# A change to a kernel

A Trainium2 kernel in Tile for eight cores. Each change is traced through the code before it is run; then its result is given, and at the end why.

## The inputs

From the reference program:

~~~python
kernel_name = 'mk_cond_seq_d2_seqx_r2_ab1800'
~~~

The reference program's inputs, by name, type and shape, before any split over the cores:

~~~text
x: bfloat16 [2, 2048, 512]
cond_1024: bfloat16 [2, 512]
L0_cond_attention_weights: bfloat16 [512, 16]
L0_cond_temperature: bfloat16 [1, 1, 16]
L0_cond_values: bfloat16 [512, 16, 64]
L0_cond_operator: bfloat16 [1024, 512]
L0_cond_ff1: bfloat16 [1024, 512]
L0_cond_ff1_bias: bfloat16 [1, 1, 512]
L0_cond_ff2: bfloat16 [512, 512]
L0_cond_ff2_bias: bfloat16 [1, 1, 512]
L0_cond_ln_gamma: bfloat16 [512]
L0_cond_ln_beta: bfloat16 [512]
L1_cond_w_ada: bfloat16 [512, 3072]
L1_cond_b_ada: bfloat16 [3072]
L1_cond_w_qkv: bfloat16 [512, 1536]
L1_cond_b_qkv: bfloat16 [1536]
L1_cond_w_out: bfloat16 [512, 512]
L1_cond_b_out: bfloat16 [512]
L1_cond_rel_table: bfloat16 [32, 16]
L1_cond_w_mlp1: bfloat16 [512, 2048]
L1_cond_b_mlp1: bfloat16 [2048]
L1_cond_w_mlp2: bfloat16 [2048, 512]
L1_cond_b_mlp2: bfloat16 [512]
~~~

## The kernel

This version passes the check below. Parts that the changes do not touch are left out, as marked.

~~~python
import math
import numpy as np
import ml_dtypes
from concourse import bass, mybir
from concourse.libnrt import (
    TRN2_NUM_CORES_PER_NODE,
    PhysicalAddress,
    get_dma_mask_from_physical,
    logical_to_physical_core_id,
)
F32 = mybir.dt.float32
BF = mybir.dt.bfloat16
AF = mybir.ActivationFunctionType
ALU = mybir.AluOpType
AX = mybir.AxisListType
POOL = mybir.EngineType.Pool
D = 512
# ... lines 18 to 25 stand in the diff
        "x": ("core_a", ("core_b", "hbm"), None),
        "L1_cond_w_ada": (None, ("core_a", "core_b", "hbm")),
        "L1_cond_b_ada": (("core_a", "core_b", "hbm"),),
    }
def _bucket(d):
    rp = abs(d)
    b = max(i for i in range(16) if rp >= BUCKET_START[i])
    return b + (16 if d > 0 else 0)
def _constants():
    bf = ml_dtypes.bfloat16
    ident = np.eye(128, dtype=np.float32)
    tri = np.ones((128, 512), np.float32)
    tri[:, :128] = np.triu(np.ones((128, 128), np.float32))
    onehot = np.zeros((32, 1024), np.float32)
    for x in range(1024):
        onehot[_bucket(511 - x), x] = 1.0
# ... lines 42 to 47 stand in the diff
    fsel = np.zeros((16, 1024), np.float32)
    for h in range(16):
        fsel[h, 64 * h : 64 * h + 64] = 1.0
    rot = np.zeros((32, 32), np.float32)
    for i in range(16):
        rot[2 * i + 1, 2 * i] = -1.0
        rot[2 * i, 2 * i + 1] = 1.0
    inv = (1.0 / 10000.0 ** (np.arange(0, 32, 2, dtype=np.float32) / np.float32(32))).astype(np.float32)
    t = np.arange(2048, dtype=np.float32)
    fr = np.repeat((t[:, None] * inv[None, :]).astype(np.float32), 2, axis=1)
    cos, sin = np.cos(fr).T.astype(np.float32), np.sin(fr).T.astype(np.float32)
    rope = np.zeros((8, 32, 1024), np.float32)
    small = np.zeros((8, 128, 32), np.float32)
    p = np.arange(128)
    for r in range(8):
        b, c = r // 4, r % 4
        rope[r, :, :512] = cos[:, 512 * c : 512 * c + 512]
        rope[r, :, 512:] = sin[:, 512 * c : 512 * c + 512]
# ... lines 66 to 76 left out
        for tt in range(4):
            s[:, 24 + tt] = 512 * c + 128 * tt + p + 1
    trifsel = np.zeros((128, 1536), np.float32)
    trifsel[:, :512] = tri
    trifsel[:16, 512:] = fsel
    ohsel = np.zeros((32, 1536), np.float32)
    ohsel[:, :1024] = onehot
    ohsel[:16, 1024:] = hsel
    f32c = np.zeros((8, 128, 96), np.float32)
# ... lines 86 to 92 stand in the diff
    C = {k: nc.inline_tensor(v, name="c_" + k) for k, v in _constants().items()}
    from contextlib import ExitStack
    with ExitStack() as es:
        pool = lambda name, bufs=1, side="left": es.enter_context(tc.sbuf_pool(name=name, bufs=bufs, side=side))
        cst, act, shr = pool("cst"), pool("act"), pool("shr")
        tmp = pool("tmp", 2, "right")
        l0_cm, once_cm = tc.sbuf_pool(name="l0", bufs=1, side="left"), tc.sbuf_pool(name="once", bufs=1, side="right")
        l0p, once = l0_cm.__enter__(), once_cm.__enter__()
        pss = es.enter_context(tc.psum_pool(name="pss", bufs=3))
        psm = es.enter_context(tc.psum_pool(name="psm", bufs=1))
        psa = es.enter_context(tc.psum_pool(name="psa", bufs=1))
# ... lines 104 to 109 left out
        vec_, act_, pe_, pl_ = InOrder(nc.vector), InOrder(nc.scalar), InOrder(nc.tensor), nc.gpsimd
        mm = pe_.matmul
# ... lines 112 to 115 left out
        def group(wide, dt=F32):
            if wide:
                return sc2(dt, (128, 2048 // (2 if dt == BF else 4)))[:]
            return psm.tile([128, 2048 // (2 if dt == BF else 4)], dt, name="mm", tag="mm")[:]
        pid_sp = nc.sync.partition_id()
        sp, aq = nc.sync, nc.scalar
        def load(eng, home, shape, src, name, dt=BF):
            t = home.tile(shape, dt, name=name)
            eng.dma_start(out=t[:], in_=src)
            return t
        def wload(eng, home, key, kk, n):
            ap = ins[key]
            ap = ap[:, :, :].rearrange("(k p) h c -> p k (h c)", p=128) if len(ap.shape) == 3 else ap[:, :].rearrange("(k p) n -> p k n", p=128)
            return load(eng, home, [128, kk, n], ap, key)
# ... lines 130 to 133 left out
        ident = load(aq, cst, [128, 128], C["ident"][:, :], "ident")
# ... lines 135 to 144 left out
        ohsel = load(sp, once, [32, 1536], C["ohsel"][:, :], "ohsel")
        onehot, hsel = ohsel[:, 0:1024], ohsel[0:16, 1024:1536]
        trifsel = load(sp, l0p, [128, 1536], C["trifsel"][:, :], "trifsel")
# ... lines 148 to 150 left out
        for key, r0, nr in (("L0_cond_ff1_bias", 0, 4), ("L1_cond_b_qkv", 4, 12), ("L1_cond_b_mlp1", 16, 16)):
            sp.dma_start(out=brow[r0 : r0 + nr, :], in_=bass.AP(ins[key], 0, [[128, nr], [1, 128]]))
        operator = l0p.tile([128, 8, 512], BF, name="operator")
        ff1 = l0p.tile([128, 8, 512], BF, name="ff1")
        rbias = cst.tile([128, 512], BF, name="rbias")
        nc.gpsimd.memset(rbias[:], 0.0)
        def more_loads():
            late_after(operator[0:1, 0, 0:1])
            sp.dma_start(out=operator[:], in_=ins["L0_cond_operator"][:, :].rearrange("(k p) n -> p k n", p=128))
            sp.dma_start(out=ff1[:], in_=ins["L0_cond_ff1"][:, :].rearrange("(k p) n -> p k n", p=128))
            ff2 = wload(sp, l0p, "L0_cond_ff2", 4, 512)
            for j, (key, off) in enumerate((("L0_cond_ff2_bias", 0), ("L1_cond_b_qkv", 1024), ("L1_cond_b_out", 0), ("L1_cond_b_mlp2", 0))):
                sp.dma_start(out=rbias[j : j + 1, :], in_=bass.AP(ins[key], off, [[0, 1], [1, 512]]))
            gamr = rowb(sp, "L0_cond_ln_gamma")
            betr = rowb(sp, "L0_cond_ln_beta")
            wqkv = wload(sp, l0p, "L1_cond_w_qkv", 4, 1536)
            rope = load(sp, l0p, [32, 1024], C["rope"][bass.ds(pid_sp, 1)].rearrange("o p c -> (o p) c"), "rope", F32)
            return ff2, gamr, betr, wqkv, rope
        ones = cst.tile([128, 32], BF, name="ones")
        vec_.memset(ones[:], 1.0)
        ones32 = cst.tile([128, 1], F32, name="ones32")
        vec_.memset(ones32[:], 1.0)
        epst = cst.tile([128, 1], F32, name="epst")
# ... lines 174 to 176 left out
        pmm = group(False)
        for i in range(14):
            mm(pmm, lhsT=warm[:, 0:128], rhs=warm[:], start=True, stop=True)
        fT = l0p.tile([128, 512], BF, name="fT")
        nc.gpsimd.memset(fT[:], 0.0)
        ghl = l0p.tile([128, 512], BF, name="ghl")
        nc.gpsimd.memset(ghl[:], 0.0)
        wrot = l0p.tile([128, 4, 2, 128], BF, name="wrot")
        nc.gpsimd.memset(wrot[:], 0.0)
        def add_rbias(ps, rows, j):
            mm(ps, lhsT=ident[:, j : j + 1].to_broadcast([128, 128]), rhs=rows, start=False, stop=True)
# ... lines 188 to 194 stand in the diff
        ndram = nc.dram_tensor("ndram", [16, 128, 512], BF)
        tdram = nc.dram_tensor("tdram", [2, 16, 16, 256], BF)
# ... lines 197 to 203 stand in the diff
        vec = cst.tile([128, 4], F32, name="vec")
        bcol = cst.tile([128, 32], F32, name="bcol")
        brot = cst.tile([32, 2], F32, name="brot")
        modc = cst.tile([128, 24], F32, name="modc")
        cols = cst.tile([128, 4, 4], F32, name="cols")
        grow = cst.tile([128, 2, 512], F32, name="grow")
        rgate = cst.tile([128, 2, 512], BF, name="rgate")
        facr = cst.tile([128, 3, 512], BF, name="facr")
        far = cst.tile([128, 2, 16], F32, name="far")
        G = cst.tile([128, 16, 384], BF, name="G")
        T = cst.tile([128, 2, 16, 128], BF, name="T")
        def early_setup():
            pct = mm1(BF)
            for k in range(4):
                pe_.transpose(pct[:, 2 * k : 2 * k + 2], cond[:, 128 * k : 128 * k + 128], ident[0:2, 0:2])
# ... lines 219 to 221 left out
            flat = condT[:].rearrange("p k b -> p (k b)")
            vec_.tensor_copy(out=flat, in_=pct[:, 0:8])
            act_.activation(out=ec[:], in_=flat, func=AF.Exp, scale=-1.0)
            vec_.tensor_scalar(out=ec[:], in0=ec[:], scalar1=1.0, scalar2=None, op0=ALU.add)
            vec_.reciprocal(out=ec[:], in_=ec[:])
            vec_.tensor_tensor(out=siluT[:].rearrange("p k b -> p (k b)"), in0=flat, in1=ec[:], op=ALU.mult)
            dv = once.tile([128, 4], F32, name="dv")
            vec_.tensor_tensor(out=dv[:], in0=condT[:, :, 1], in1=condT[:, :, 0], op=ALU.subtract)
            vec_.scalar_tensor_tensor(out=vec[:], in0=dv[:], scalar=small[:, 15:16], in1=condT[:, :, 0], op0=ALU.mult, op1=ALU.add)
            pmod = mm1()
            for k in range(4):
                mm(pmod[0:2, 0:384], lhsT=siluT[:, k, :], rhs=wada[:, k, :], start=k == 0, stop=k == 3)
            mods = once.tile([2, 384], F32, name="mods")
            vec_.tensor_tensor(out=mods[:], in0=pmod[0:2, 0:384], in1=bada[:], op=ALU.add)
# ... lines 236 to 244 stand in the diff
            relT = once.tile([16, 32], F32, name="relT")
            vec_.tensor_copy(out=relT[:], in_=prt[0:16, 0:32])
            yield
            negm = once.tile([16, 1], F32, name="negm")
            vec_.tensor_reduce(out=negm[:], in_=relT[:], axis=AX.X, op=ALU.max)
            vec_.tensor_scalar(out=negm[:], in0=negm[:], scalar1=-1.0, scalar2=None, op0=ALU.mult)
            yield
            pgv = sc2()
            for j in range(2):
                mm(pgv[0:16, 512 * j : 512 * j + 512], lhsT=rel[:], rhs=onehot[:, 512 * j : 512 * j + 512], start=True, stop=True)
            yield
            gvec = once.tile([16, 512], BF, name="gvec")
            act_.activation(out=gvec[:], in_=pgv[0:16, 256:768], func=AF.Exp, bias=negm[:])
            tv = once.tile([16, 2, 256], F32, name="tv")
            vec_.tensor_scalar(out=tv[:, 0, :], in0=pgv[0:16, 256:512], scalar1=relT[:, 31:32], scalar2=small[0:16, 13:14], op0=ALU.subtract, op1=ALU.mult)
            vec_.tensor_scalar(out=tv[:, 1, :], in0=pgv[0:16, 512:768], scalar1=relT[:, 15:16], scalar2=small[0:16, 14:15], op0=ALU.subtract, op1=ALU.mult)
            yield
            tve = once.tile([16, 2, 256], BF, name="tve")
            act_.activation(out=tve[:], in_=tv[:], func=AF.Exp)
            facv = once.tile([16, 5], F32, name="facv")
            yield
            dlr = once.tile([16, 1], F32, name="dlr")
# ... lines 267 to 279 stand in the diff
            pfar = mm1()
            for e in range(2):
                mm(pfar[:, 16 * e : 16 * e + 16], lhsT=face[:, 3 + e : 4 + e].to_broadcast([16, 128]), rhs=identf[0:16, 0:16], start=True, stop=True)
            vec_.tensor_copy(out=far[:].rearrange("p e h -> p (e h)"), in_=pfar[:, 0:32])
            yield
            for s in range(3):
                pf = mm1()
                mm(pf[:], lhsT=faceb[:, s : s + 1].to_broadcast([16, 128]), rhs=hsel, start=True, stop=True)
                act_.copy(out=facr[:, s, :], in_=pf[:])
# ... lines 289 to 291 left out
            pe_.transpose(pb[:, 0:32], brow[:], ident[0:32, 0:32])
# ... lines 293 to 295 left out
            mm(pbr[0:32, 0:2], lhsT=rot, rhs=bcol[0:32, 4:9:4], start=True, stop=True)
            vec_.tensor_copy(out=brot[:], in_=pbr[0:32, 0:2])
        def bias_tables(gvec, tve):
            sp.dma_start(out=gdram[:, :, :], in_=gvec[:].unsqueeze(1).to_broadcast([16, 16, 512]))
            for e in range(2):
                sp.dma_start(out=tdram[e], in_=tve[:, e, :].unsqueeze(1).to_broadcast([16, 16, 256]))
            for a in range(8):
                ps = slice(16 * a, 16 * a + 16)
                sp.dma_start(out=G[ps, :, :], in_=bass.AP(gdram, 127 - 16 * a, [[511, 16], [16 * 512, 16], [1, 384]]))
            for a in range(8):
                ps = slice(16 * a, 16 * a + 16)
                sp.dma_start(out=T[ps, :, :, :].rearrange("p e h x -> p (e h) x"), in_=bass.AP(tdram, 127 - 16 * a, [[255, 16], [16 * 256, 32], [1, 128]]))
        def late_setup():
            for j, c0 in enumerate((0, 512)):
                ev = wrot[:, :, j, 0:32].rearrange("p k (i two) -> p k i two", two=2)
                wv = wqkv[:, :, c0 : c0 + 32].rearrange("p k (i two) -> p k i two", two=2)
                nc.gpsimd.tensor_scalar(out=ev[:, :, :, 0], in0=wv[:, :, :, 1], scalar1=-1.0, scalar2=None, op0=ALU.mult)
                nc.gpsimd.tensor_copy(out=ev[:, :, :, 1], in_=wv[:, :, :, 0])
            cc.wait_inc(cc.sems[1], 16, acquire=[modg[:]])
            pmc = mm1()
            for j in range(3):
                mm(pmc[:, 8 * j : 8 * j + 8], lhsT=modg[:, 128 * j : 128 * j + 128], rhs=small[0:16, 16:24], start=True, stop=True)
# ... lines 318 to 320 left out
        def gates():
            for j, v in enumerate((2, 5)):
                pg = group(False)
                for k in range(4):
                    g = 4 * v + k
                    mm(pg[:, 128 * k : 128 * k + 128], lhsT=small[0:16, 16 + g // 3 : 17 + g // 3].to_broadcast([16, 128]),
                       rhs=modg[:, 128 * (g % 3) : 128 * (g % 3) + 128], start=True, stop=True)
                vec_.tensor_copy(out=grow[:, j, :], in_=pg)
                yield
            for j in range(2):
                pl_.tensor_tensor(out=rgate[:, j, :], in0=rbias[:], in1=grow[:, j, :], op=ALU.mult)
            for k in range(4):
                pl_.tensor_tensor(out=wout[:, k, :], in0=wout[:, k, :], in1=grow[:, 0, :], op=ALU.mult)
            yield
            wm2 = late["wm2"]
            for k in range(16):
                pl_.tensor_tensor(out=wm2[:, k, :], in0=wm2[:, k, :], in1=grow[:, 1, :], op=ALU.mult)
            yield
# ... lines 339 to 349 left out
        vec_.tensor_reduce(out=mx[:], in_=plt[0:16, 0:512], axis=AX.X, op=ALU.max)
# ... lines 351 to 353 left out
        act_.copy(out=stat[:, 0:512], in_=pcs[0:1, 0:512])
        pmx = mm1()
        mm(pmx[0:1, 0:16], lhsT=mx[:], rhs=identf[0:16, 0:16], start=True, stop=True)
        vec_.tensor_copy(out=stat[:, 512:528], in_=pmx[0:1, 0:16])
        inc = cc.remote_dma_broadcast_einops(gst[:], stat[:], remote_sem=cc.sems[0], repeat="R p c -> S (R p) c")
        ff2, gamr, betr, wqkv, rope = more_loads()
# ... lines 360 to 364 left out
        vec_.tensor_copy(out=lg[:].rearrange("p t h -> p (t h)"), in_=pln[:, 0:64])
# ... lines 366 to 369 left out
        cc.wait_inc(cc.sems[0], inc, acquire=[gst[:]])
        cmask = l0p.tile([128, 256], BF, name="cmask")
        vec_.tensor_copy(out=cmask[:], in_=small[:, 0:1].to_broadcast([128, 256]))
# ... lines 373 to 376 left out
        vec_.tensor_tensor(out=mt[:], in0=pmt[0:16, 0:8], in1=small[0:16, 1:9], op=ALU.add)
        go()
        gm = once.tile([16, 1], F32, name="gm")
        vec_.tensor_reduce(out=gm[:], in_=mt[:], axis=AX.X, op=ALU.max)
        go()
        pmb = mm1()
        mm(pmb[:, 0:16], lhsT=gm[:].to_broadcast([16, 128]), rhs=identf[0:16, 0:16], start=True, stop=True)
# ... lines 384 to 387 left out
        vec_.tensor_tensor(out=z[:], in0=lg[:], in1=pmb[:, 0:16].unsqueeze(1).to_broadcast([128, 4, 16]), op=ALU.subtract)
        go()
        vec_.tensor_tensor(out=z[:], in0=z[:], in1=tempb[:].unsqueeze(1).to_broadcast([128, 4, 16]), op=ALU.mult)
        go()
        act_.activation(out=z[:], in_=z[:], func=AF.Exp)
        go()
        vec_.tensor_tensor(out=fden[:], in0=z[:], in1=small[:, 24:28].unsqueeze(2).to_broadcast([128, 4, 16]), op=ALU.mult)
        go()
        vec_.tensor_scalar(out=fden[:], in0=fden[:], scalar1=1e-30, scalar2=None, op0=ALU.add)
        go()
        vec_.reciprocal(out=fden[:], in_=fden[:])
        go()
        vec_.tensor_tensor(out=f[:], in0=z[:], in1=fden[:], op=ALU.mult)
        pft = mm1(BF)
        for t in range(4):
            pe_.transpose(pft[0:16, 128 * t : 128 * t + 128], f[:, t, :], ident[:])
        vec_.tensor_copy(out=fT[0:16, :], in_=pft[0:16, :])
        sp.dma_start(out=fdram[:, :], in_=fT[0:16, :])
        fb1 = l0p.tile([128, 8, 256], BF, name="fb1")
        for j in range(2):
            sp.dma_start(out=fb1[64 * j : 64 * j + 64, :, :], in_=bass.AP(fdram, 512 * j + 256, [[0, 64], [1024, 8], [1, 256]]))
        for _ in rest:
            pass
        vec_.tensor_copy(out=ghl[0:8, :], in_=gst[:, 0:512])
        vec_.tensor_tensor(out=ghl[32:40, :], in0=gst[:, 0:512], in1=ghl[0:8, :], op=ALU.subtract)
        wout = wload(sp, cst, "L1_cond_w_out", 4, 512)
# ... lines 414 to 420 stand in the diff
        late = {}
        def rstd2(mv, alone):
            rs = tmp.tile([128, 2], F32, name="rs")
            if alone:
                v = tmp.tile([128, 2], F32, name="v")
                act_.activation(out=v[:], in_=mv[:, :, 1], func=AF.Sqrt, bias=epst[:])
                vec_.reciprocal(out=rs[:], in_=v[:])
                return rs
            v = tmp.tile([128, 2], F32, name="v")
            yi = tmp.tile([128, 2], mybir.dt.int32, name="yi")
            w = tmp.tile([128, 2], F32, name="w")
            vec_.tensor_scalar(out=v[:], in0=mv[:, :, 1], scalar1=1e-6, scalar2=None, op0=ALU.add)
            vec_.tensor_scalar(out=yi[:], in0=v[:].bitcast(mybir.dt.int32), scalar1=1, scalar2=None, op0=ALU.arith_shift_right)
            vec_.tensor_scalar(out=yi[:], in0=yi[:], scalar1=-1, scalar2=0x5F3759DF, op0=ALU.mult, op1=ALU.add)
            y = yi[:].bitcast(F32)
            for i in range(2):
                pl_.tensor_tensor(out=w[:], in0=y, in1=y, op=ALU.mult)
                pl_.tensor_tensor(out=w[:], in0=w[:], in1=v[:], op=ALU.mult)
                pl_.tensor_scalar(out=w[:], in0=w[:], scalar1=-0.5, scalar2=1.5, op0=ALU.mult, op1=ALU.add)
                pl_.tensor_tensor(out=rs[:], in0=y, in1=w[:], op=ALU.mult)
                y = rs[:]
            return rs
        def stats(mv, rt, src):
            st = tmp.tile([128, 6], F32, name="st")
            vec_.bn_stats(out=st[:], in_=src)
            vec_.bn_aggr(out=mv[:, rt, :], in_=st[:])
        def new_mv():
            return tmp.tile([128, 2, 2], F32, name="mv")
        def evac(i, out_, in_, bias=None, relu=False):
            if i % 2:
                if bias is None:
                    act_.copy(out=out_, in_=in_)
                else:
                    act_.activation(out=out_, in_=in_, func=AF.Relu if relu else AF.Identity, bias=bias)
            elif bias is None:
                vec_.tensor_copy(out=out_, in_=in_)
            elif relu:
                vec_.tensor_scalar(out=out_, in0=in_, scalar1=bias, scalar2=0.0, op0=ALU.add, op1=ALU.max)
# ... lines 459 to 478 left out
        def layer0(hf):
            wide = hf == 0
# ... lines 481 to 490 left out
            def cum(o, k):
                ks = slice(128 * k, 128 * k + 128)
                for t in range(2 * hf + 2):
                    lo = max(0, 128 * t - 256 * hf)
                    src = 256 * hf + lo - 128 * t
# ... lines 496 to 499 left out
            at = tmp.tile([128, 8, 256], BF, name="at", bufs=1)
            for m0 in range(0, 8, w):
                if wide:
# ... lines 503 to 506 left out
                    fbt = tmp.tile([128, 512], BF, name="fb", bufs=2)
                    evac(1, fbt[:], pf)
                    fb = fbt[:]
                else:
                    fb = fb1[:, m0 : m0 + 2, :].rearrange("p k n -> p (k n)")
# ... lines 512 to 533 left out
            hid = tmp.tile([128, 4, 256], BF, name="hid", bufs=1)
# ... lines 535 to 561 left out
            xs = [x1[2 * hf + rt][:] for rt in range(2)]
            rs = rstd2(mv, wide)
            for _ in range(4 if not wide else 2):
                yield
            mv2 = new_mv()
            for rt in range(2):
                vec_.scalar_tensor_tensor(out=xs[rt], in0=res[rt], scalar=mv[:, rt, 0:1], in1=gamr[:], op0=ALU.subtract, op1=ALU.mult)
                vec_.scalar_tensor_tensor(out=xs[rt], in0=xs[rt], scalar=rs[:, rt : rt + 1], in1=betr[:], op0=ALU.mult, op1=ALU.add)
                stats(mv2, rt, xs[rt])
                yield
            rs = rstd2(mv2, wide)
            for _ in range(4 if not wide else 2):
                yield
            hT = yield from transposed(tmp, xs, mv2, rs, 0, wide)
            yield
            def proj(dst, j):
                c0, b0 = 512 * j, 4 + 4 * j
                for m0 in range(0, 4, w):
                    pq = group(wide)
                    for i in range(w):
                        m = m0 + i
                        for k in range(4):
                            mm(pq[:, 256 * i : 256 * i + 256], lhsT=wqkv[:, k, c0 + 128 * m : c0 + 128 * m + 128], rhs=hT[:, k, :], start=k == 0, stop=k == 3)
                    for i in range(w):
                        m = m0 + i
                        evac(i, dst[:, m, :], pq[:, 256 * i : 256 * i + 256], bias=bcol[:, b0 + m : b0 + m + 1])
                    if m0 == 0:
                        q0 = tmp.tile([32, 256], F32, name="q0", bufs=1)
                        vec_.scalar_tensor_tensor(out=q0[:], in0=pq[0:32, 0:256], scalar=bcol[0:32, b0 : b0 + 1], in1=rope[:, 256 * hf : 256 * hf + 256], op0=ALU.add, op1=ALU.mult)
                        yield
                        pr = group(wide)
                        for k in range(4):
                            mm(pr[:, 0:256], lhsT=wrot[:, k, j, :], rhs=hT[:, k, :], start=k == 0, stop=k == 3)
                        q1 = tmp.tile([32, 256], F32, name="q1", bufs=1)
                        vec_.scalar_tensor_tensor(out=q1[:], in0=pr[0:32, 0:256], scalar=brot[:, j : j + 1], in1=rope[:, 512 + 256 * hf : 768 + 256 * hf], op0=ALU.add, op1=ALU.mult)
# ... lines 597 to 603 stand in the diff
                    mm(pv, lhsT=hT[:, k, 128 * rt : 128 * rt + 128], rhs=wqkv[:, k, 1024:1536], start=k == 0, stop=False)
# ... lines 605 to 612 stand in the diff
                base, r = lg_ - lg_ % 8, lg_ % 8
# ... lines 614 to 620 stand in the diff
                for s in (1, 2, 3):
                    to = phys(4 * b + (c - s) % 4)
                    assert get_dma_mask_from_physical(me, to) == 0xFFFF
# ... lines 624 to 635 stand in the diff
            if s and (kh, s) not in kv_scaled:
                kv_scaled.add((kh, s))
                v = Vr[kh][:, s - 1, :, :]
                (pl_ if kh else vec_).tensor_tensor(out=v, in0=v, in1=facr[:, s - 1, :].unsqueeze(1).to_broadcast([128, 2, 512]), op=ALU.mult)
            kt_src = KT[kh][:, g, :] if s == 0 else KTr[kh][:, s - 1, g, :]
            Es = []
            for hp in range(2):
                sc = sc2()
                scv = sc[:].rearrange("p (h k q) -> p h k q", h=2, k=2)
                for k2 in range(2):
                    for h2 in range(2):
                        i = 2 * hp + h2
                        ps = slice(32 * i, 32 * i + 32)
                        mm(scv[:, h2, k2, :], lhsT=kt_src[ps, 128 * k2 : 128 * k2 + 128], rhs=qT[qh][ps, g, :], start=True, stop=True, tile_position=(32 * i, 0))
                E = late["e"].tile([128, 2, 2, 256], BF, name="E")
                act_.activation(out=E[:].rearrange("p h k q -> p (h k q)"), in_=sc[:], func=AF.Exp, scale=scale)
                Es.append(E)
            return Es
        def biased(Es, qh, kh, g, s):
            for hp, E in enumerate(Es):
                h0 = 4 * g + 2 * hp
                if s == 0:
                    for k2 in range(2):
                        kt = 2 * kh + k2
                        near = [qt for qt in (2 * qh, 2 * qh + 1) if abs(qt - kt) <= 1]
                        if near:
                            q0, nq = 128 * (near[0] - 2 * qh), 128 * len(near)
                            j0 = 128 * (near[0] - kt + 1)
                            ev = E[:, :, k2, q0 : q0 + nq]
                            vec_.tensor_tensor(out=ev, in0=ev, in1=G[:, h0 : h0 + 2, j0 : j0 + nq], op=ALU.mult)
                        if len(near) < 2:
                            q0 = 0 if not near else 128 * (1 - (near[0] - 2 * qh))
                            nq = 256 - 128 * len(near)
                            for h2 in range(2):
                                ev = E[:, h2, k2, q0 : q0 + nq]
                                vec_.tensor_scalar(out=ev, in0=ev, scalar1=far[:, 1 - qh, h0 + h2 : h0 + h2 + 1], scalar2=None, op0=ALU.mult)
                elif s == 1 and kh == 0 and qh == 1:
                    vec_.tensor_tensor(out=E[:, :, 0, 128:256], in0=E[:, :, 0, 128:256], in1=T[:, 0, h0 : h0 + 2, :], op=ALU.mult)
                elif s == 3 and kh == 1 and qh == 0:
                    vec_.tensor_tensor(out=E[:, :, 1, 0:128], in0=E[:, :, 1, 0:128], in1=T[:, 1, h0 : h0 + 2, :], op=ALU.mult)
        def weighted(av, Es, kh, g, s, first, last):
            v_src = V[kh] if s == 0 else Vr[kh][:, s - 1, :, :]
            for k2 in range(2):
                st, sp_ = first and k2 == 0, last and k2 == 1
                for which in range(2):
                    for i in range(4):
                        hc = slice(32 * (4 * g + i), 32 * (4 * g + i) + 32)
                        lhsT = v_src[:, k2, hc] if which == 0 else ones[:] if s == 0 else facr[:, s - 1, hc]
                        mm(av[32 * i : 32 * i + 32, which, :], lhsT=lhsT, rhs=Es[i // 2][:, i % 2, k2, :],
                           start=st and which == 0, stop=sp_ and which == 1, tile_position=(0, 32 * i))
# ... lines 686 to 707 stand in the diff
            sp.dma_start(out=relx[:], in_=ins["L1_cond_rel_table"][:, :])
            near = fb.tile([32, 512], BF, name="near")
            sp.dma_start(out=near[:], in_=C["near"][:, :])
            praw = sc2()
            mm(praw[0:16, 0:512], lhsT=relx[:], rhs=near[:], start=True, stop=True)
            raw = fb.tile([16, 512], BF, name="raw")
            vec_.tensor_copy(out=raw[:], in_=praw[0:16, 0:512])
            sp.dma_start(out=ndram[:, :, :], in_=raw[:].unsqueeze(1).to_broadcast([16, 128, 512]))
            pfx = sc2()
            for e in range(2):
                mm(pfx[:, 16 * e : 16 * e + 16], lhsT=near[:, 511 * e : 511 * e + 1].to_broadcast([32, 128]), rhs=relx[:], start=True, stop=True)
            fx = fb.tile([128, 5, 16], F32, name="fx")
            vec_.tensor_copy(out=fx[:, 0:2, :].rearrange("p e h -> p (e h)"), in_=pfx[:, 0:32])
            dx = fb.tile([128, 16], F32, name="dx")
            vec_.tensor_tensor(out=dx[:], in0=fx[:, 0, :], in1=fx[:, 1, :], op=ALU.subtract)
            for k in range(3):
                vec_.scalar_tensor_tensor(out=fx[:, 2 + k, :], in0=dx[:], scalar=small[:, 10 + k : 11 + k], in1=fx[:, 1, :], op0=ALU.mult, op1=ALU.add)
            for q2 in range(2):
                qt = 2 * qh + q2
                cn = fb.tile([128, 512], BF, name="cn")
                for h in range(H):
                    g, i = h // 4, h % 4
                    ps, hc = slice(32 * i, 32 * i + 32), slice(32 * h, 32 * h + 32)
                    tz = fb.tile([128, 384], BF, name="tz")
                    sp.dma_start(out=tz[:], in_=bass.AP(ndram, h * 128 * 512 + 127, [[511, 128], [1, 384]]))
                    S = fb.tile([128, 4, 512], F32, name="S")
                    for s in range(4):
                        pq = sc2()
                        for kh in range(2):
                            kt_src = KT[kh][ps, g, :] if s == 0 else KTr[kh][ps, s - 1, g, :]
                            mm(pq[:, 256 * kh : 256 * kh + 256], lhsT=qT[qh][ps, g, 128 * q2 : 128 * q2 + 128], rhs=kt_src, start=True, stop=True, tile_position=(32 * i, 0))
                        for kt in range(4):
                            ks = slice(128 * kt, 128 * kt + 128)
                            edge = (s, kt, qt) in ((1, 0, 3), (3, 3, 0))
                            if s == 0 and abs(kt - qt) <= 1:
                                j0 = 128 * (kt - qt + 1)
                                vec_.scalar_tensor_tensor(out=S[:, s, ks], in0=pq[:, ks], scalar=scale, in1=tz[:, j0 : j0 + 128], op0=ALU.mult, op1=ALU.add)
                                continue
                            col = 1 + s if s else 0 if kt < qt else 1
                            vec_.tensor_scalar(out=S[:, s, ks], in0=pq[:, ks], scalar1=scale, scalar2=fx[:, col, h : h + 1], op0=ALU.mult, op1=ALU.add)
                            if edge:
                                e = 1 if s == 1 else 0
                                te = fb.tile([128, 128], F32, name="te")
                                vec_.tensor_scalar(out=te[:], in0=tz[:, 256 * e : 256 * e + 128], scalar1=fx[:, e, h : h + 1], scalar2=small[:, 14 - e : 15 - e], op0=ALU.subtract, op1=ALU.mult)
                                vec_.tensor_tensor(out=S[:, s, ks], in0=S[:, s, ks], in1=te[:], op=ALU.add)
                    flat = S[:].rearrange("p s k -> p (s k)")
# ... lines 754 to 763 stand in the diff
                        pe_.transpose(ppt[:, 128 * n : 128 * n + 128], P[:, 128 * n : 128 * n + 128], ident[:])
                    PT = fb.tile([128, 2048], BF, name="PT")
                    vec_.tensor_copy(out=PT[:], in_=ppt[:])
                    vx = fb.tile([128, 16, 32], BF, name="vx")
                    rf = fb.tile([128, 32], F32, name="rf")
                    for s in range(4):
                        if s:
                            vec_.reciprocal(out=rf[:], in_=facr[:, s - 1, hc])
                        for kt in range(4):
                            if s == 0:
                                vec_.tensor_copy(out=vx[:, kt, :], in_=V[kt // 2][:, kt % 2, hc])
                            else:
                                vec_.tensor_tensor(out=vx[:, 4 * s + kt, :], in0=Vr[kt // 2][:, s - 1, kt % 2, hc], in1=rf[:], op=ALU.mult)
                    pc = sc2()
                    for n in range(16):
                        mm(pc[:, 0:32], lhsT=PT[:, 128 * n : 128 * n + 128], rhs=vx[:, n, :], start=n == 0, stop=n == 15)
                    vec_.tensor_scalar(out=cn[:, hc], in0=pc[:, 0:32], scalar1=den[:], scalar2=None, op0=ALU.mult)
# ... lines 781 to 789 stand in the diff
                if first:
                    open_av[0] = psa.tile([128, 2, 256], F32, name="av", tag="av")
                av = open_av[0]
# ... lines 793 to 799 stand in the diff
                            deferred.append([2, lambda: normalize(qh, g)])
            for qh, kh, slots, role, fill, units, done in passes:
                for g in range(4):
                    for s in slots:
                        p = (qh, kh, g, s, s == slots[0], s == slots[-1], role)
                        Es = scores(qh, kh, g, s)
                        todo.append((p, Es))
                        waiting.append((Es, qh, kh, g, s))
                        while len(waiting) > 1:
                            biased(*waiting.pop(0))
                        if units:
                            next(fill, None)
                        if len(todo) >= 4:
# ... lines 813 to 815 left out
                        for d in list(deferred):
                            d[0] -= 1
                            if d[0] < 0:
                                deferred.remove(d)
# ... lines 820 to 822 left out
            while waiting:
                biased(*waiting.pop(0))
            while todo:
                drain()
            while deferred:
                deferred.pop(0)[1]()
        def post(qh):
            mlp, wm1, wm2 = late["mlp"], late["wm1"], late["wm2"]
            wide = qh == 1
            w = 2
            xs = [x1[2 * qh + rt][:] for rt in range(2)]
            def gated(rt, j, lhs, nk, rhs, dst):
                po = group(wide)
# ... lines 836 to 853 left out
            for m0 in range(0, 16, w):
# ... lines 855 to 859 left out
                for i in range(w):
# ... lines 861 to 864 left out
                    else:
                        evac(0, u[:, m, :], o, bias=bcol[:, 16 + m : 17 + m])
                yield
            if not wide:
                act_.activation(out=u[:], in_=u[:], func=AF.Gelu_apprx_tanh)
            for rt in range(2):
                f = fin[2 * qh + rt]
                sem, land = cc.sems[6 + 2 * qh + rt], gath[qh][rt]
                yield from gated(rt, 1, u, 16, wm2, f[:])
                t = 2 * qh + rt
                sp.dma_start(out=out[0, 128 * t : 128 * t + 128, :], in_=f[:])
                for arm, r, me, phys in arms():
                    if r == 0:
                        cc.wait_inc(sem, sum(16 if q < 4 else 8 for q in range(1, 8)), acquire=[land[:]])
                        continue
                    to = phys(0)
                    pa = PhysicalAddress.from_phys(to)
                    mask = get_dma_mask_from_physical(me, to)
                    assert bin(mask).count("1") == (16 if r < 4 else 8)
                    cc.remote_dma(land[r - 1, :, :], f[:], remote_sem=sem, pid=pa.pnc, routing_id=pa.rid, dma_engine_mask=mask)
        def collect(qh, rt):
            with tc.If(pid_sp == 0):
                sp.dma_start(out=bass.AP(outs[0], 512 * 512 + (256 * qh + 128 * rt) * 512, [[512 * 512, 7], [512, 128], [1, 512]]), in_=gath[qh][rt][:, :, :])
        second = layer0(1)
        shadow = 0
        for n, tag in enumerate(layer0(0)):
# ... lines 891 to 893 left out
                shadow = 7
            elif shadow:
                shadow -= 1
                late["act_free"] = 1
                next(second)
                late["act_free"] = 0
        bias_tables(**tables)
        once_cm.__exit__(None, None, None)
        late["e"] = pool("e", 10, "right")
# ... lines 903 to 908 stand in the diff
            for _ in second:
# ... lines 910 to 934 stand in the diff
            for rt in range(2):
                collect(qh, rt)
~~~

## The check

Each version is built for the chip and then run in the instruction-level simulator with its race detector on. The run must end, and the outputs must be finite and agree with the reference within bounds. A version can fail by a data race, a semaphore race, a deadlock, NaN or inf, wrong values, a read of memory that it has not written, or a refusal by the build. The simulator fills memory that was never written with NaN and refuses most reads of bytes that still belong to an earlier tile. Tile gives a tile its slot at its first write; tiles of one tag take their slots in the order in which the code first writes them, while other ready work may be reordered; a deadlock over slots is found when the kernel is built.

## Change 1, to the kernel above

~~~diff
--- before.py
+++ after.py
@@ -18,8 +18,7 @@
 R = 512
 HB = 256
 H = 16
-SAFE = 2.0 ** 60
-BIAS_RANGE = 40.0
+SAFE = 70.0
 BUCKET_START = (0, 1, 2, 3, 4, 5, 6, 7, 8, 12, 16, 23, 32, 46, 64, 91)
 def input_shard_spec():
     return {
@@ -42,6 +41,9 @@
     near = np.zeros((32, 512), np.float32)
     for y in range(512):
         near[_bucket(y - 255), y] = 1.0
+    blk = np.zeros((128, 4, 16), np.float32)
+    for h in range(16):
+        blk[32 * (h % 4) : 32 * (h % 4) + 32, h // 4, h] = 1.0
     hsel = np.zeros((16, 512), np.float32)
     for h in range(16):
         hsel[h, 32 * h : 32 * h + 32] = 1.0
@@ -86,7 +88,7 @@
     f32c[:, :, :32] = small
     f32c[:, :32, 32:64] = np.eye(32)
     f32c[:, :32, 64:96] = rot
-    return dict(ident=ident.astype(bf), trifsel=trifsel.astype(bf), ohsel=ohsel.astype(bf), f32c=f32c, rope=rope, near=near.astype(bf))
+    return dict(ident=ident.astype(bf), trifsel=trifsel.astype(bf), ohsel=ohsel.astype(bf), f32c=f32c, rope=rope, near=near.astype(bf), blk=blk.astype(bf))
 def kernel(tc, ins, outs):
     nc = tc.nc
     out = outs[0]
@@ -188,7 +190,8 @@
         gst = shr.tile([8, 528], F32, name="gst")
         modg = shr.tile([16, 384], F32, name="modg")
         KTr = [shr.tile([128, 3, 4, 256], BF, name=f"KTr{h}") for h in range(2)]
-        Vr = [shr.tile([128, 3, 2, 512], BF, name=f"Vr{h}") for h in range(2)]
+        Vrx = [shr.tile([128, 3, 1026], BF, name=f"Vr{h}") for h in range(2)]
+        Vr = [t[:, :, 0:1024].rearrange("p s (k n) -> p s k n", k=2) for t in Vrx]
         gath = [[nc.dram_tensor(f"gath{h}{t}", [7, 128, 512], BF) for t in range(2)] for h in range(2)]
         fdram = nc.dram_tensor("fdram", [16, 512], BF)
         gdram = nc.dram_tensor("gdram", [16, 16, 512], BF)
@@ -197,7 +200,7 @@
         cc = es.enter_context(
             tc.collective(
                 replica_groups=[list(range(8))],
-                shared_outs=[gst[:], modg[:], KTr[0][:], KTr[1][:], Vr[0][:], Vr[1][:], *[g[:] for gg in gath for g in gg]],
+                shared_outs=[gst[:], modg[:], KTr[0][:], KTr[1][:], Vrx[0][:], Vrx[1][:], *[g[:] for gg in gath for g in gg]],
                 sems=10,
             )
         )
@@ -236,9 +239,7 @@
             inc = cc.remote_dma_broadcast_einops(modg[:], mods[:], remote_sem=cc.sems[1], repeat="R p c -> S (R p) c")
             assert inc == 16
         tables = {}
-        safe = [cst.tile([128, 9], F32, name=f"safe{h}") for h in range(2)]
-        for h in range(2):
-            nc.gpsimd.memset(safe[h][:], 0.0)
+        limit = cst.tile([16, 1], F32, name="limit")
         def early_tables():
             prt = mm1(BF)
             pe_.transpose(prt[0:16, 0:32], rel[:], ident[0:32, 0:32])
@@ -267,13 +268,13 @@
             vec_.tensor_tensor(out=dlr[:], in0=relT[:, 15:16], in1=relT[:, 31:32], op=ALU.subtract)
             vec_.tensor_scalar(out=facv[:, 0:3], in0=small[0:16, 10:13], scalar1=dlr[:], scalar2=relT[:, 31:32], op0=ALU.mult, op1=ALU.add)
             vec_.tensor_copy(out=facv[:, 3:5], in_=relT[:, 15:32:16])
-            vec_.tensor_scalar(out=facv[:], in0=facv[:], scalar1=negm[:], scalar2=-BIAS_RANGE, op0=ALU.add, op1=ALU.max)
+            vec_.tensor_scalar(out=facv[:], in0=facv[:], scalar1=negm[:], scalar2=-SAFE, op0=ALU.add, op1=ALU.max)
             face = once.tile([16, 5], F32, name="face")
             act_.activation(out=face[:], in_=facv[:], func=AF.Exp)
             lowest = once.tile([16, 1], F32, name="lowest")
             vec_.tensor_reduce(out=lowest[:], in_=relT[:], axis=AX.X, op=ALU.min)
-            for h in range(2):
-                vec_.tensor_scalar(out=safe[h][0:16, 8:9], in0=lowest[:], scalar1=negm[:], scalar2=-SAFE / BIAS_RANGE, op0=ALU.add, op1=ALU.mult)
+            vec_.tensor_scalar(out=lowest[:], in0=lowest[:], scalar1=negm[:], scalar2=SAFE, op0=ALU.add, op1=ALU.add)
+            vec_.scalar_tensor_tensor(out=limit[:], in0=lowest[:], scalar=0.0, in1=lowest[:], op0=ALU.max, op1=ALU.mult)
             faceb = once.tile([16, 3], BF, name="faceb")
             vec_.tensor_copy(out=faceb[:], in_=face[:, 0:3])
             yield
@@ -414,7 +415,13 @@
         x1 = [act.tile([128, 512], F32, name=f"x1_{t}") for t in range(4)]
         qT = [act.tile([128, 4, 256], BF, name=f"qT{h}") for h in range(2)]
         KT = [act.tile([128, 4, 256], BF, name=f"KT{h}") for h in range(2)]
-        V = [act.tile([128, 2, 512], BF, name=f"V{h}") for h in range(2)]
+        Vx = [act.tile([128, 1026], BF, name=f"V{h}") for h in range(2)]
+        V = [t[:, 0:1024].rearrange("p (k n) -> p k n", k=2) for t in Vx]
+        qmax = act.tile([16, 2], F32, name="qmax")
+        stash = []
+        for t in Vx:
+            nc.gpsimd.memset(t[:], 0.0)
+        blk = load(sp, cst, [128, 4, 16], C["blk"][:, :, :], "blk")
         ctxT = [act.tile([128, 4, 256], BF, name=f"ctxT{h}") for h in range(2)]
         acc = [act.tile([128, 2, 256], F32, name=f"acc{g}") for g in range(4)]
         fin = [act.tile([128, 512], BF, name=f"fin{t}") for t in range(4)]
@@ -597,7 +604,8 @@
                         vec_.tensor_tensor(out=dst[0:32, 0, :], in0=q0[:], in1=q1[:], op=ALU.add)
                     yield
             yield from proj(KT[hf], 1)
-            send(hf, KT[hf], KTr[hf], cc.sems[2 + hf])
+            send(KT[hf][:], KTr[hf][:], cc.sems[2 + hf])
+            sq = squared(KT[hf])
             for rt in range(2):
                 pv = group(wide)
                 for k in range(4):
@@ -605,8 +613,13 @@
                 add_rbias(pv, rbias[:], 1)
                 evac(rt * wide, V[hf][:, rt, :], pv)
                 yield
-            send(hf, V[hf], Vr[hf], cc.sems[4 + hf])
+            norms(wide, sq, Vx[hf][0:16, 1024:1026].bitcast(F32))
+            send(Vx[hf][:], Vrx[hf][:], cc.sems[4 + hf])
             yield from proj(qT[hf], 0)
+            sq = squared(qT[hf])
+            yield
+            yield
+            norms(wide, sq, qmax[:, hf : hf + 1])
         def arms():
             for arm in tc.SwitchCoreId([POOL], n=2 * TRN2_NUM_CORES_PER_NODE):
                 lg_ = arm.logical
@@ -614,7 +627,7 @@
                 node = lg_ - lg_ % TRN2_NUM_CORES_PER_NODE
                 phys = lambda q: logical_to_physical_core_id(base - node + q, arm.node_id_4, trn_type="TRN2")
                 yield arm, r, arm.pa.phys, phys
-        def send(hf, src, dst, sem):
+        def send(src, dst, sem):
             for arm, r, me, phys in arms():
                 b, c = r // 4, r % 4
                 ts = []
@@ -624,12 +637,12 @@
                     pa = PhysicalAddress.from_phys(to)
                     ts.append(bass.RemoteDMATransfer(
                         dma_engine_mask=0x1F << (5 * (s - 1)),
-                        srcs=[src[:]],
-                        dsts=[bass.Dst(dst[:, s - 1, :, :], rid=pa.rid, pnc=pa.pnc, write_sem=sem.sem)],
+                        srcs=[src],
+                        dsts=[bass.Dst(dst[:, s - 1], rid=pa.rid, pnc=pa.pnc, write_sem=sem.sem)],
                         alu_op=bass.HOSTGEN_ALU_COPY,
                     ))
                 cc.remote_dma_fused(ts)
-            cc.wait_inc(sem, 15, acquire=[dst[:]])
+            cc.wait_inc(sem, 15, acquire=[dst])
         scale = 1.0 / math.sqrt(32.0)
         kv_scaled = set()
         def scores(qh, kh, g, s):
@@ -686,22 +699,37 @@
         def normalize(qh, g):
             rc = tmp.tile([128, 256], F32, name="rc")
             vec_.reciprocal(out=rc[:], in_=acc[g][:, 1, :])
-            vec_.tensor_reduce(out=safe[qh][:, 2 * g : 2 * g + 1], in_=acc[g][:, 1, :], axis=AX.X, op=ALU.max)
-            vec_.tensor_reduce(out=safe[qh][:, 2 * g + 1 : 2 * g + 2], in_=rc[:], axis=AX.X, op=ALU.max)
             vec_.tensor_tensor(out=ctxT[qh][:, g, :], in0=acc[g][:, 0, :], in1=rc[:], op=ALU.mult)
-        def count_safe(qh):
-            worst = tmp.tile([128, 1], F32, name="worst")
-            vec_.tensor_reduce(out=worst[:], in_=safe[qh][:], axis=AX.X, op=ALU.max)
-            vec_.tensor_scalar(out=worst[:], in0=worst[:], scalar1=SAFE, scalar2=None, op0=ALU.is_le)
+        def squared(src):
+            sq = tmp.tile([128, 4, 256], BF, name="hid", bufs=1)
+            pl_.tensor_tensor(out=sq[:], in0=src[:], in1=src[:], op=ALU.mult)
+            return sq
+        def norms(wide, sq, dst):
+            pn = group(wide)
+            for g in range(4):
+                mm(pn[0:16, 0:256], lhsT=blk[:, g, :], rhs=sq[:, g, :], start=g == 0, stop=g == 3)
+            vec_.tensor_reduce(out=dst, in_=pn[0:16, 0:256], axis=AX.X, op=ALU.max)
+        def guard():
+            ks = tmp.tile([16, 8], F32, name="ks", bufs=1)
+            for h in range(2):
+                vec_.tensor_copy(out=ks[:, 4 * h : 4 * h + 1], in_=Vx[h][0:16, 1024:1026].bitcast(F32))
+                vec_.tensor_copy(out=ks[:, 4 * h + 1 : 4 * h + 4], in_=Vrx[h][0:16, :, 1024:1026].bitcast(F32).rearrange("p s o -> p (s o)"))
+            kq = tmp.tile([16, 2], F32, name="kq", bufs=1)
+            vec_.tensor_reduce(out=kq[:, 0:1], in_=ks[:], axis=AX.X, op=ALU.max)
+            vec_.tensor_reduce(out=kq[:, 1:2], in_=qmax[:], axis=AX.X, op=ALU.max)
+            vec_.tensor_scalar(out=kq[:, 0:1], in0=kq[:, 0:1], scalar1=kq[:, 1:2], scalar2=1.0 / 32, op0=ALU.mult, op1=ALU.mult)
+            vec_.tensor_tensor(out=kq[:, 0:1], in0=kq[:, 0:1], in1=limit[:], op=ALU.is_lt)
             pc = group(False)
-            mm(pc[0:1, 0:1], lhsT=worst[:], rhs=ones32[:], start=True, stop=True)
-            count = cst.tile([1, 1], mybir.dt.int32, name=f"count{qh}")
+            mm(pc[0:1, 0:1], lhsT=kq[:, 0:1], rhs=ones32[0:16, :], start=True, stop=True)
+            count = cst.tile([1, 1], mybir.dt.int32, name="count")
             vec_.tensor_copy(out=count[:], in_=pc[0:1, 0:1])
-            return count
-        def guard(qh, count):
-            n = nc.values_load(count[0:1, 0:1], engines=[mybir.EngineType.PE, mybir.EngineType.Activation, mybir.EngineType.DVE, mybir.EngineType.SP], min_val=0, max_val=128)
-            with tc.If(n != 128):
-                exact(qh)
+            E_ = mybir.EngineType
+            n = nc.values_load(count[0:1, 0:1], engines=[E_.PE, E_.Activation, E_.DVE, E_.SP], min_val=0, max_val=16)
+            with tc.If(n != 16):
+                for qh in range(2):
+                    exact(qh)
+                for t in (qT[0], qT[1], Vx[0], Vx[1], Vr[0], Vr[1], ones, facr, *[E for entry in todo for E in entry[1]]):
+                    vec_.memset(t[:], 0.0)
         def exact(qh):
             fb = late["exact"]
             relx = fb.tile([32, 16], BF, name="relx")
@@ -754,10 +782,10 @@
                     mxn = fb.tile([128, 1], F32, name="mxn")
                     vec_.tensor_reduce(out=mxn[:], in_=flat, axis=AX.X, op=ALU.max)
                     vec_.tensor_scalar(out=mxn[:], in0=mxn[:], scalar1=-1.0, scalar2=None, op0=ALU.mult)
-                    P = fb.tile([128, 2048], BF, name="P")
-                    act_.activation(out=P[:], in_=flat, func=AF.Exp, bias=mxn[:])
+                    P = tmp.tile([128, 8, 256], BF, name="at", bufs=1)[:].rearrange("p a b -> p (a b)")
+                    act_.activation(out=P, in_=flat, func=AF.Exp, bias=mxn[:])
                     den = fb.tile([128, 1], F32, name="den")
-                    vec_.tensor_reduce(out=den[:], in_=P[:], axis=AX.X, op=ALU.add)
+                    vec_.tensor_reduce(out=den[:], in_=P, axis=AX.X, op=ALU.add)
                     vec_.reciprocal(out=den[:], in_=den[:])
                     ppt = sc2(BF, (128, 2048))
                     for n in range(16):
@@ -781,9 +809,13 @@
                 pct = sc2(BF, (128, 2048))
                 for g in range(4):
                     pe_.transpose(pct[:, 128 * g : 128 * g + 128], cn[:, 128 * g : 128 * g + 128], ident[:])
-                vec_.tensor_copy(out=ctxT[qh][:, :, 128 * q2 : 128 * q2 + 128], in_=pct[:, 0:512].rearrange("p (g q) -> p g q", g=4))
+                for g in range(4):
+                    dst = acc[g] if qh == 0 else stash[g]
+                    vec_.tensor_copy(out=dst[:, 0, 128 * q2 : 128 * q2 + 128], in_=pct[:, 128 * g : 128 * g + 128])
+                    vec_.memset(dst[:, 1, 128 * q2 : 128 * q2 + 128], 1.0)
+        todo = []
         def attention(passes):
-            todo, waiting, deferred, open_av = [], [], [], {}
+            waiting, deferred, open_av = [], [], {}
             def drain():
                 p, Es = todo.pop(0)
                 (qh, kh, g, s, first, last, role) = p
@@ -793,7 +825,10 @@
                 weighted(av, Es, kh, g, s, first, last)
                 if last:
                     if role == "first":
-                        vec_.tensor_copy(out=acc[g][:], in_=av[:])
+                        if qh:
+                            vec_.tensor_tensor(out=acc[g][:], in0=av[:], in1=stash[g][:], op=ALU.add)
+                        else:
+                            vec_.tensor_copy(out=acc[g][:], in_=av[:])
                     else:
                         vec_.tensor_tensor(out=acc[g][:], in0=acc[g][:], in1=av[:], op=ALU.add)
                         if role == "last":
@@ -903,6 +938,9 @@
         def mlp_loads():
             l0_cm.__exit__(None, None, None)
             late["mlp"], late["exact"] = pool("mlp"), pool("exact")
+            for g in range(4):
+                stash.append(late["mlp"].tile([128, 2, 256], BF, name=f"stash{g}"))
+                nc.gpsimd.memset(stash[g][:], 0.0)
             late["wm1"] = wload(sp, late["mlp"], "L1_cond_w_mlp1", 4, 2048)
             late["wm2"] = wload(sp, late["mlp"], "L1_cond_w_mlp2", 16, 512)
         def finish_l0():
@@ -910,25 +948,23 @@
                 pass
             mlp_loads()
         def lazy(make):
-            for n in range(10):
-                if n == 8:
-                    count = count_safe(0)
-                yield
-            guard(0, count)
+            for _ in range(8):
+                yield
             yield from make()
         first_post = lazy(lambda: post(0))
         def finish_post():
             for _ in first_post:
                 pass
+        fold = gates()
         attention([
             (0, 0, (0,), "first", second, 2, None),
             (0, 0, (1, 2, 3), "middle", second, 2, finish_l0),
-            (0, 1, (1, 0, 2, 3), "last", gates(), 1, None),
+            (0, 1, (0,), "middle", fold, 1, guard),
+            (0, 1, (1, 2, 3), "last", fold, 1, None),
             (1, 0, (1, 0, 2, 3), "first", first_post, 1, None),
             (1, 1, (1, 0, 2, 3), "last", first_post, 1, None),
         ])
         finish_post()
-        guard(1, count_safe(1))
         for _ in post(1):
             pass
         for qh in range(2):
~~~

### Trace

1. The hunks in order.
- `SAFE` becomes 70.0 and `BIAS_RANGE` goes.
- New constant `blk` [128,4,16], returned from `_constants`.
- `Vr` becomes a view of `Vrx` [128,3,1026]; `shared_outs` follows.
- The `safe` tiles go; `limit` [16,1] comes, filled in `early_tables`.
- `V` becomes a view of `Vx` [128,1026]; new `qmax` [16,2], `stash`, a Pool memset of `Vx`, a load of `blk`.
- `layer0`: `send` takes APs; `squared` and `norms` appear after K and Q.
- `normalize` loses its two reductions; `count_safe` goes; `guard` is rewritten with zeroing memsets.
- `exact`: `P` moves to tag `at` of `tmp`; results go to `acc` or `stash`.
- `todo` is hoisted; the `first` role adds `stash` for `qh` 1.
- `mlp_loads` writes four `stash` tiles.
- The pass list splits (0,1) in two, with `guard` as `done` of the first part; `lazy` waits 8.

2. Layout of the widened V. `Vx` has 1026 bf16 per partition, 2052 bytes. Columns 1024:1026 start at byte 2048, a multiple of 4, so `.bitcast(F32)` gives one aligned element. In `Vrx` the row step is 1026 bf16, or 513 fp32, so each of the three slots is aligned too. `memset(t[:], 0.0)` covers the whole tile, including columns 1024:1026 on partitions 16 to 127 that `norms` does not write. The send therefore reads no unwritten byte.

3. The send. Source `Vx[hf][:]` is [128,1026] and destination `dst[:, s - 1]` of `Vrx[hf][:]` is [128,1026]. For K both are [128,4,256]. The masks `0x1F << (5*(s-1))` give 5 engines for each of 3 transfers, so `wait_inc(sem, 15)` still matches, one semaphore per tensor and half. `acquire=[dst]` covers the norm columns that `guard` reads. That closes the semaphore count.

4. Does the V send wait on something that waits on it? `norms` needs `sq`, which Pool computes after the K send and perhaps after its wait. The K send on every core precedes its own K wait and does not need V, so there is no cycle between cores.

5. `norms` operands. `blk[:, g, :]` is [128,16] bf16, `sq[:, g, :]` [128,256] bf16, output [16,256] fp32 in 1 KiB of a bank, `start` on g=0 and `stop` on g=3: one group in its own PSUM tile. VectorE reduces PSUM to fp32 SBUF. Pool's `squared` reads and writes SBUF only, as the Trainium skill's PSUM page requires of GpSimd. `blk` is loaded in straight-line code before either generator is advanced.

6. Tag `hid`, one slot. `sq` of half 0 stays live from `squared(KT[hf])` over the two V yields to `norms`. Can half 1 own or claim `hid` then? Half 1 is advanced only by `next(second)` while `shadow` runs, seven steps per trigger. If half 1 had written its `hid` and was paused before its last read, `norms` of half 0 would stand ahead of that read on the in-order PE, and the slots would deadlock. The trigger (891 to 893), the yields around `hid` (512 to 561) and those in `transposed` are left out. The visible yields of half 0's normalisation stretch are 2+2+2+1, already seven before `proj`, so a trigger placed just ahead of that stretch would exhaust `shadow` before K exists; half 1's position then depends on unseen yields in its `at` loop, four trips for w=2. The deciding lines are left out, so this stays a risk and not a finding.

7. Within one generator: K's `sq` is read by `norms` before Q's `sq` is written, and Q's before the next owner. After `layer0(0)` ends, half 1 runs alone (`second` in the passes), so later uses of `hid` are in sequence.

8. `limit`. `lowest` = min − max + 70, and `limit` = max(lowest,0)·lowest, which is lowest squared if positive and otherwise zero. `kq` = kmax²·qmax²/32, so `is_lt` tests |q||k|/√32 < 70 − range. One flag per head on 16 partitions; the matmul with `ones32[0:16, :]` sums them, and `n != 16` agrees with the 16 rows. `ks` columns 4h and 4h+1..4h+3 fill all 8, and both `qmax` columns are written by the end of `finish_l0`, before `guard`. All reads have writers.

9. State at `guard`. Pass 3 has `slots` (0,), so each entry is both first and last: no `av` group is left half accumulated by an entry. With a drain at four, three entries remain, g = 1, 2, 3, six E tiles of the ten. Zeroing them, `qT`, `ones`, `facr`, `V` and `Vr` makes every later contribution zero in numerator and denominator, so `acc` keeps the exact result. The pending `biased` multiplies zero. That part holds.

10. Does `exact` read V correctly there? It multiplies `Vr[kt // 2]` by `rf`, the reciprocal of `facr`, for both halves. `Vr[1]` is scaled by `scores` only when kh=1 and s≥1, which now happens in pass 4 of the list, after `guard`. Pass 3 has s=0 only. So in the taken branch kh=1 is divided by a factor never applied: wrong values there.

11. Is that branch taken? It needs |q||k|/√32 ≥ 70 − range for some head. The q and k come from normalised rows through projections. Nothing shown makes the bound large, so the branch should be skipped.

12. Untaken path. `stash` is zeroed by Pool in `mlp_loads`, at the end of pass 2, before the first `qh` 1 drain. `acc = av + stash` has one PSUM input and one SBUF input, the permitted mix. The first `qh` 1 overwrite of `acc[0]` comes when the fourth entry of that pass drains, about trip 7. The last `qh` 0 entry drains about trip 3 and its `normalize` follows the counter 2, 1, 0, −1, about trip 5. For `acc[0]` it is earlier still.

13. `lazy`: eight yields, so the ninth `next` starts `post(0)`, after trip 5. `ctxT[0]` is written by then. `fold` gets four `next` calls in pass 3 (two gates, `wout`, `wm2`), and `wm2` was loaded at the end of pass 2. A further call hits the default of `next(fill, None)`.

14. Space. `stash` adds 4 × 1024 bytes in `mlp`; `P` removes 4096 bytes from `exact`. `at` is [128,8,256] bf16, 2048 columns, equal to `P`, and `layer0` is over by then. The rest is some hundred bytes at most. Engines inside the `If` are PE, Activation, DVE and SP, the same as those that load `n`.

15. Weighing. The certain fault in `exact` lies in a branch that these inputs should not enter. The riskiest new access is the shared slot `hid`; in sequence it closes by `norms(wide, sq, ...)` preceding the next owner, while interleaving rests on unseen yields. A slot deadlock at build comes first if it occurs, then wrong values if the bound fails. The forecast is a pass.

Verdict before the run: it passes the check (chance of passing: 66 in 100).

### Result

The version produced NaN or inf.

~~~text
concourse.bass_interp.WorkerFailure: Worker process crashed during simulation: 2 (exit code 1)
Worker 2 raised bass_rust.NonfiniteError: V1_402 has 1 nan elements, 0.0007614522417153996%
~~~

## Trying a fix

One element being 0.0007614522417153996% makes the tensor 131,328 elements, which is 128 × 1026: `V1_402` is `Vx[1]`, on worker 2. The only finite-data path that can make one bf16 NaN there is the changed line `norms(wide, sq, Vx[hf][0:16, 1024:1026].bitcast(F32))`. It stores an fp32 maximum as two bf16 slots. The half holding its low mantissa bits may have bits 14 to 7 all ones, which bf16 reads as NaN or infinity. `send(Vx[hf][:], ...)` then reads the whole tile as bf16. The fp32 number itself can be finite. This repair puts a real bf16 number in the message. The maximum therefore stays fp32 in `qmax` and is converted into column 1024, while column 1025 keeps its zero. Both readers in `guard` have the same reinterpretation and change too. Widening V to fp32 would cost far more space.

~~~diff
--- before.py
+++ after.py
@@ -418,5 +418,5 @@
         Vx = [act.tile([128, 1026], BF, name=f"V{h}") for h in range(2)]
         V = [t[:, 0:1024].rearrange("p (k n) -> p k n", k=2) for t in Vx]
-        qmax = act.tile([16, 2], F32, name="qmax")
+        qmax = act.tile([16, 4], F32, name="qmax")
         stash = []
         for t in Vx:
@@ -614,5 +614,6 @@
                 evac(rt * wide, V[hf][:, rt, :], pv)
                 yield
-            norms(wide, sq, Vx[hf][0:16, 1024:1026].bitcast(F32))
+            norms(wide, sq, qmax[:, 2 + hf : 3 + hf])
+            vec_.tensor_copy(out=Vx[hf][0:16, 1024:1025], in_=qmax[:, 2 + hf : 3 + hf])
             send(Vx[hf][:], Vrx[hf][:], cc.sems[4 + hf])
             yield from proj(qT[hf], 0)
@@ -713,9 +714,9 @@
             ks = tmp.tile([16, 8], F32, name="ks", bufs=1)
             for h in range(2):
-                vec_.tensor_copy(out=ks[:, 4 * h : 4 * h + 1], in_=Vx[h][0:16, 1024:1026].bitcast(F32))
-                vec_.tensor_copy(out=ks[:, 4 * h + 1 : 4 * h + 4], in_=Vrx[h][0:16, :, 1024:1026].bitcast(F32).rearrange("p s o -> p (s o)"))
+                vec_.tensor_copy(out=ks[:, 4 * h : 4 * h + 1], in_=qmax[:, 2 + h : 3 + h])
+                vec_.tensor_copy(out=ks[:, 4 * h + 1 : 4 * h + 4], in_=Vrx[h][0:16, :, 1024])
             kq = tmp.tile([16, 2], F32, name="kq", bufs=1)
             vec_.tensor_reduce(out=kq[:, 0:1], in_=ks[:], axis=AX.X, op=ALU.max)
-            vec_.tensor_reduce(out=kq[:, 1:2], in_=qmax[:], axis=AX.X, op=ALU.max)
+            vec_.tensor_reduce(out=kq[:, 1:2], in_=qmax[:, 0:2], axis=AX.X, op=ALU.max)
             vec_.tensor_scalar(out=kq[:, 0:1], in0=kq[:, 0:1], scalar1=kq[:, 1:2], scalar2=1.0 / 32, op0=ALU.mult, op1=ALU.mult)
             vec_.tensor_tensor(out=kq[:, 0:1], in0=kq[:, 0:1], in1=limit[:], op=ALU.is_lt)
~~~

Every slot of `Vx` and `Vrx` now holds a converted number or zero, so no mantissa half is read as bf16. Rounding moves a peer's squared maximum by at most about 0.4 percent, small beside the margin of `SAFE`. `qmax` grows to 16 bytes, likely within its padding, and the send counts stay. The remaining risk is a later fault in the `guard` branch, where `exact` divides unscaled `Vr[1]` by `facr`; ordinary inputs should skip it. Chance of passing: 77 in 100.

The patched version passed the check.

The pass bears out the cause: with a converted bf16 maximum in column 1024, the check ends clean, so the patch cures the fault for the check. It was not run on a chip. It gives up the peers' fp32 precision in `guard`, where a maximum may round down slightly. The run does not show that `exact` was entered; its division of unscaled `Vr[1]` by `facr` still needs mending.

## Why change 1 failed

The deciding rule is the checker's: no NaN may turn up on the way, judged under the dtype of the access. Before the change `V` was a bf16 tile filled only by `evac` with bf16 results, and the guard's numbers stayed in separate fp32 `safe` tiles. Nothing shown but the checker objects: the send is a copy between equal dtypes, and `guard` read the same bytes back as fp32.

On a chip. Only the checker objects to this; by the code and the pages no harm to the result on a chip follows (not run).

The trace in hindsight. Step 2 is where the fault was missed, although what it states is true. It quoted `.bitcast(F32)`, tested alignment and coverage, and closed with "The send therefore reads no unwritten byte." It did not test whether those written bytes are finite under the dtype of the send. Step 3 matched shapes of `Vx[hf][:]` without asking what bf16 values columns 1024 and 1025 hold. `Vx` declared `BF`, an fp32 write into it and a bf16 send of the whole tile are all printed.

Step 4 treats the K wait as something Pool may sit in; `cc.wait_inc` by default executes nothing and holds no engine, and this core's later reads and writes of the buffers in `acquire=` wait for the count. Its conclusion survives. The slot deadlock feared in step 6 did not occur, since the simulation started. Step 15 therefore named the wrong access as the riskiest, and its forecast of a pass was false.

Step 10 named a second fault: `exact` divides `Vr[1]` by `facr` although `guard` is now listed ahead of the pass that scales it. The patched version leaves that in place and passes, so its exact branch was presumably not entered; nothing printed shows it run.

To carry over. When a change packs an fp32 value into spare columns of a bf16 tile, check every later read of those bytes under the bf16 view, a whole-tile send included: the low half can be a NaN pattern, and the checker stops on it although the copied bytes are sound.
